# A change to a kernel

A Trainium2 kernel in raw Bass. Each change is traced through the code before it is run; then its result is given, and at the end why.

## The inputs

From the reference program:

~~~python
kernel_name = 'mk_gnn_ffn_d2_gnn_r16_2277e5'
~~~

The reference program's inputs, by name, type and shape:

~~~text
x: float32 [3125, 256]
src: int32 [100000]
dst: int32 [100000]
L0_gnn_W1: float32 [256, 256]
L0_gnn_a_src1: float32 [8, 32]
L0_gnn_a_dst1: float32 [8, 32]
L0_gnn_b1: float32 [256]
L0_gnn_W2: float32 [256, 256]
L0_gnn_a_src2: float32 [1, 256]
L0_gnn_a_dst2: float32 [1, 256]
L0_gnn_b2: float32 [256]
L0_ffn_gamma: float32 [256]
L0_ffn_beta: float32 [256]
L0_ffn_Wr: float32 [256, 8]
L0_ffn_br: float32 [8]
L0_ffn_W1: float32 [8, 256, 512]
L0_ffn_b1: float32 [8, 512]
L0_ffn_W2: float32 [8, 512, 256]
L0_ffn_b2: float32 [8, 256]
L1_gnn_Wq: float32 [256, 256]
L1_gnn_bq: float32 [256]
L1_gnn_Wk: float32 [256, 256]
L1_gnn_bk: float32 [256]
L1_gnn_Wv: float32 [256, 256]
L1_gnn_bv: float32 [256]
L1_gnn_Wp: float32 [256, 256]
L1_gnn_bp: float32 [256]
L1_gnn_ln_g: float32 [256]
L1_gnn_ln_b: float32 [256]
L1_gnn_W1: float32 [1024, 256]
L1_gnn_b1: float32 [1024]
L1_gnn_W2: float32 [256, 1024]
L1_gnn_b2: float32 [256]
L1_ffn_sW1: float32 [256, 256]
L1_ffn_sb1: float32 [256]
L1_ffn_sW2: float32 [256, 128]
L1_ffn_sb2: float32 [128]
L1_ffn_sW3: float32 [128, 256]
L1_ffn_sb3: float32 [256]
L1_ffn_eW1: float32 [4, 256, 128]
L1_ffn_eb1: float32 [4, 128]
L1_ffn_eW2: float32 [4, 128, 64]
L1_ffn_eb2: float32 [4, 64]
L1_ffn_eW3: float32 [4, 64, 256]
L1_ffn_eb3: float32 [4, 256]
L1_ffn_gW: float32 [256, 4]
L1_ffn_gb: float32 [4]
~~~

## The kernel

This version passes the check below. Parts that the changes do not touch are left out, as marked.

~~~python
from contextlib import ExitStack
import concourse.bass as bass
from concourse import mybir
P = 128
N = 3125
NT = -(-N // P)
NP = NT * P
LAST = N - (NT - 1) * P
F = 256
KF = F // P
HEADS = 8
E = 100000
EP = 125
EJ = E // EP
KEYS = 1024
CELLS = NP * NP
CH = 400
NCH = NP // CH
NB = NCH * NT
PAD = 16384000
STEPS = 1024
ST = 5
NL = NT // ST
TC = 5
TN = TC * P
TH = TN // 2
NTC = NT // TC
# ... lines 28 to 42 left out
class Core:
    def __init__(self, nc, ctx):
        self.nc, self.ctx, self.count, self.used = nc, ctx, 0, []
# ... lines 46 to 61 left out
    def sb(self, ctx, name, shape, dt=F32):
        self.count += 1
        return ctx.enter_context(self.nc.sbuf_tensor(f"{name}_{self.count}", shape, dt))
    def ps(self, ctx, name, shape, dt=F32):
        self.count += 1
        return ctx.enter_context(self.nc.psum_tensor(f"{name}_{self.count}", shape, dt))
# ... lines 68 to 76 left out
FREE_UNIT, FREE_SHIFT, FREE_MASK = 13 * BANK_PERIOD, 15, 255
SETS = 4
IN_TABLE = "made on the chip from 807 tiles and 200 blocks, never negative"
GROUP = 5
def merged(k):
    return k * (k + 1) // 2
def stage_front(core, a, g, g2, keys, count, tile):
# ... lines 84 to 90 stand in the diff
        part = core.sb(ctx, "parts", [P, 3, EJ + NT], I32)
        low = core.sb(ctx, "key_low", [P, EJ + NT])
        other = core.sb(ctx, "keys_other", [P, KEYS])
        row = core.sb(ctx, "row_number", [P, 4], I32)
        bit = core.sb(ctx, "row_bits", [P, TURNS + 1], I32)
        sign = core.sb(ctx, "row_signs", [P, TURNS + 1])
        diag = core.sb(ctx, "sign_diagonals", [P, TURNS, P])
        high = core.sb(ctx, "upper_keys", [P, 512])
        normed = g2.place[:, NT * (F + H):NT * (F + H) + 8 * F].rearrange("p (t f) -> p t f", f=F)
# ... lines 100 to 103 left out
        h = g2.place[:, 0:NT * (F + H)].rearrange("p (t f) -> p t f", f=F + H)
        ab = core.sb(ctx, "a_rows", [P, 4, F])
        wa = core.sb(ctx, "w_times_a", [P, KF, F])
        wd = core.sb(ctx, "w_dst", [P, KF, H])
        wd2 = core.sb(ctx, "w_dst_2", [P, KF, 1])
        es = core.sb(ctx, "es", [P, NT, H])
        pad = core.sb(ctx, "pad", [P, NT])
        top = core.sb(ctx, "top", [P, H])
        allm = core.sb(ctx, "greatest", [P, H])
        av = core.sb(ctx, "a_factor", [P, NT, H])
# ... lines 114 to 124 left out
        s_w, s_w2, s_wx, s_proj, s_h, s_far, s_top, s_all, s_bias, s_exp = (core.sem(n) for n in (
# ... lines 126 to 135 left out
        with nc.Block() as block:
            @block.sync
            def _(sp):
                sp.dma_start(g.wx[:, :, 0:F], a["L0_gnn_W1"].rearrange("(k p) n -> p k n", p=P)).then_inc(s_w, 16)
                for k, r in enumerate((a["L0_gnn_a_src1"], a["L0_gnn_a_dst1"])):
                    sp.dma_start(ab[:, k, :], r.rearrange("h d -> (h d)").partition_broadcast(P)).then_inc(s_w, 16)
# ... lines 142 to 145 left out
                for c in range(NTC):
                    first, whole = c * TC, TC if c < NTC - 1 else TC - 1
                    sp.dma_start(X[:, first:first + whole, :],
                                 a["x"][first * P:(first + whole) * P, :].rearrange("(t p) f -> p t f", p=P)).then_inc(s_x[c], 16)
                sp.dma_start(X[0:LAST, NT - 1, :], a["x"][(NT - 1) * P:N, :]).then_inc(s_x[NTC - 1], 16)
                sp.dma_start(g2.wx[:, :, 0:F], a["L0_gnn_W2"].rearrange("(k p) n -> p k n", p=P)).then_inc(s_w2, 16)
                for k, r in enumerate((a["L0_gnn_a_src2"], a["L0_gnn_a_dst2"])):
                    sp.dma_start(ab[:, 2 + k, :], r.rearrange("h d -> (h d)").partition_broadcast(P)).then_inc(s_w2, 16)
                sp.wait_ge(s_w, 48)
                sp.wait_ge(s_ids, 32)
                for c in range(NTC):
                    sp.wait_ge(s_x[c], 16 if c < NTC - 1 else 32)
                sp.wait_ge(s_w2, 48)
            @block.gpsimd
            def _(pool):
                nc.gpsimd.iota(row[:, 0:1], pattern=[[0, 1]], base=0, channel_multiplier=1).then_inc(s_num, 1)
# ... lines 162 to 167 stand in the diff
                nc.gpsimd.memset(pad[:, :], 0.0).then_inc(s_far, 1)
                pool.wait_ge(s_far, 1)
                nc.gpsimd.affine_select(out=pad[:, :], in_=pad[:, :], compare_op=ALU.is_ge, fill=-1e30, base=N - 1,
                                        pattern=[[-P, NT]], channel_multiplier=-1).then_inc(s_far, 1)
                nc.gpsimd.iota(count[:, :], pattern=[[1, STEPS]], base=0, channel_multiplier=0,
                               allow_small_or_imprecise_dtypes=True).then_inc(s_far, 1)
# ... lines 174 to 178 left out
            def _(act):
                def normalize(n):
                    for t in tiles_of(n):
                        nc.scalar.activation(normed[:, t % 8, :], X[:, t, :], ACT.Identity, scale=std[:, t:t + 1], bias=shift[:, t:t + 1]
                                             ).then_inc(s_norm, 1)
                def turn(n):
                    m = len(tiles_of(n)) * P
                    for k in range(KF):
                        act.wait_ge(s_flip, KF * n + k + 1)
                        nc.scalar.copy(XT[:, k, 4 * n * P:4 * n * P + m], flip[:, k, 0:m]).then_inc(s_turn, 1)
                def take_h(n):
                    for t in tiles_of(n):
                        act.wait_ge(s_proj, t + 1)
                        nc.scalar.copy(h[:, t, :], proj[:, t % 2, 0:F + H]).then_inc(s_h, 1)
                act.wait_ge(s_id, 2)
                act.wait_ge(s_sign, 1)
                for q in range(TURNS):
                    nc.scalar.activation(diag[:, q, :], ident[:, :], ACT.Copy, scale=sign[:, q:q + 1]).then_inc(s_diag, 1)
# ... lines 197 to 207 left out
                for q in range(TURNS):
# ... lines 209 to 213 left out
                    nc.scalar.copy(high[:, :], rows[:, 1, :]).then_inc(s_high, 1)
                    if q == 1:
                        act.wait_ge(s_bias, 1)
                        for j in range(H):
                            nc.scalar.activation(av[:, :, j], es[:, :, j], ACT.Exp, bias=bA[:, j:j + 1], scale=0.2).then_inc(s_exp, 1)
                            nc.scalar.activation(g.kap[:, :, j], es[:, :, j], ACT.Exp, bias=g.bias[:, j:j + 1], scale=0.8
                                                 ).then_inc(s_exp, 1)
# ... lines 221 to 264 left out
            def _(dve):
# ... lines 266 to 270 left out
                def greatest():
                    dve.wait_ge(s_h, NT)
                    dve.wait_ge(s_far, 2)
                    link(nc.vector.tensor_tensor(es[:, :, :], h[:, :, F:F + H], pad[:, :].unsqueeze(2).to_broadcast([P, NT, H]), ALU.add))
                    nc.vector.tensor_reduce(top[:, :], es[:, :, :].rearrange("p t h -> p h t"), AX.X, ALU.max).then_inc(s_top, 1)
                def biases():
                    dve.wait_ge(s_all, 1)
                    link(nc.vector.tensor_tensor(es[:, :, :], h[:, :, F:F + H], allm[:, :].unsqueeze(1).to_broadcast([P, NT, H]), ALU.min))
                    link(nc.vector.tensor_scalar(bA[:, :], allm[:, :], -0.2, BIAS_A, ALU.mult, ALU.add))
                    nc.vector.tensor_scalar(g.bias[:, :], allm[:, :], -0.8, BIAS_K, ALU.mult, ALU.add).then_inc(s_bias, 1)
                def second_src():
                    dve.wait_ge(s_w2, 48)
                    times_a(2, g2.wx, g2.wx[:, :, F], 1)
                def second_dst():
                    times_a(3, g2.wx, wd2[:, :, 0], 1)
                    link(nc.vector.tensor_copy(g2.wdb[:, :, :, :], wd2[:, :, :].unsqueeze(3).to_broadcast([P, KF, 1, P])))
                def messages(i):
                    dve.wait_ge(s_exp, 2 * H)
# ... lines 289 to 295 stand in the diff
                    elif q == 1:
                        biases()
                    elif q < 2 + H // 2:
                        messages(q - 2)
                def before_rows(q):
                    if q == 0:
# ... lines 302 to 309 left out
                link(nc.vector.tensor_scalar(row[:, 1:2], row[:, 0:1], 1, None, ALU.logical_shift_right))
                link(nc.vector.tensor_tensor(row[:, 2:3], row[:, 0:1], row[:, 1:2], ALU.bitwise_xor))
                for q in range(TURNS):
                    nc.vector.tensor_scalar(bit[:, q:q + 1], row[:, 2:3], q, 1, ALU.logical_shift_right, ALU.bitwise_and)
                link(nc.vector.tensor_scalar(bit[:, TURNS:TURNS + 1], row[:, 0:1], 1, None, ALU.bitwise_and))
                nc.vector.tensor_scalar(sign[:, :], bit[:, :], -2.0, 1.0, ALU.mult, ALU.add).then_inc(s_sign, 1)
                dve.wait_ge(s_w, 48)
                times_a(0, g.wx, g.wx[:, :, F:F + H], H)
                times_a(1, g.wx, wd[:, :, :], H)
                nc.vector.tensor_copy(g.wdb[:, :, :, :], wd[:, :, :].unsqueeze(3).to_broadcast([P, KF, H, P])).then_inc(s_wx, 1)
# ... lines 320 to 345 left out
                for k in range(1, MERGES + 1):
                    q = k - ROW_BITS - 1
                    for j in range(q, -1, -1):
                        b, out, m = (keys, other, 1 << j) if n % 2 else (other, keys, 1 << j)
                        if j == q:
                            before_columns(q)
                            for half in range(2):
                                dve.wait_ge(s_cols, 2 * q + half + 1)
                                dve.wait_ge(s_high, 3 * q + half + 1)
# ... lines 355 to 378 left out
def stage_steps(core, keys, count, tile, d_of, s_of, at_step, at_block, place):
    nc = core.nc
    G = KEYS // P
    H = STEPS // 2
# ... lines 383 to 471 left out
def stage_counts(core, d_of, s_of, at_step, at_block, place):
# ... lines 473 to 476 left out
    with ExitStack() as ctx:
# ... lines 478 to 485 left out
        acc = core.ps(ctx, "acc", [P, 8, 512])
        flat = acc[:, :, :].rearrange("p b n -> p (b n)")
        s_num, s_zero, s_hs, s_hd, s_step, s_free, s_copy, s_clr = (core.sem(n) for n in (
            "numbers_made", "zero_made", "src_hot", "dst_hot", "step_added", "bank_free", "block_copied", "dve"))
        s_out = [core.sem("group_stored") for _ in range(2)]
        with nc.Block() as block:
# ... lines 492 to 508 left out
            def _(act):
# ... lines 510 to 515 left out
                with act.Fori(0, NCH // 2) as i:
                    for v in range(2):
                        c = 2 * i + v
                        done = steps_until(c, 0)
                        for t in range(NT):
# ... lines 521 to 525 left out
                            nc.scalar.copy(out[:, m % 2, t % GROUP, :], acc[:, t % BANKS, 0:CH]).then_inc(s_copy, 1)
# ... lines 527 to 529 left out
                            nc.scalar.copy(acc[:, t % BANKS, 0:CH], zero[:, :]).then_inc(s_free, 1)
            @block.tensor
            def _(pe):
# ... lines 533 to 535 left out
                ins.then_inc(s_free, BANKS)
                nc.tensor.sem_inc(s_step, 2 * SET)
                with pe.Fori(0, STEPS // SET // SETS) as i:
                    for u in range(SETS):
# ... lines 540 to 545 left out
                        for m in range(SET):
                            g, s = m // TURN, m % TURN
                            if s == 0:
                                pe.wait_ge(s_free, (word[g] >> FREE_SHIFT) & FREE_MASK)
# ... lines 550 to 553 left out
            def _(dve):
# ... lines 555 to 557 left out
                nc.vector.tensor_copy(num4[:, :, :], num[:, 0:P].unsqueeze(2).to_broadcast([P, P, TURN])).then_inc(s_clr, 1)
                nc.vector.tensor_copy(num2[:, :, :], num[:, :].unsqueeze(2).to_broadcast([P, CH, TWO])).then_inc(s_clr, 1)
# ... lines 560 to 570 left out
def stage_edges(core, a, g, g2):
    with ExitStack() as ctx:
# ... lines 573 to 581 left out
        stage_counts(core, d_of, s_of, at_step, at_block, g2.place)
# ... lines 583 to 585 left out
def load_counts(core, sp, cbuf, s_c, s_used, per, start=0):
    nc, C = core.nc, core.C
    rows = C[0:CELLS, 0:1].rearrange("(l t p d) o -> l p t (d o)", t=ST, p=P, d=NP)
    def load(slot, part, cols):
        sp.dma_start(cbuf[:, slot, :, :], rows[part][:, :, cols]).then_inc(s_c[slot], 16)
    def round_of_two(i, parts):
        for m in parts:
            sp.wait_ge(s_used, i * 2 * per + (m + 1) * (per // NL) + start)
            n = m + 2
            load(n % 2, n % NL, bass.ds((2 * i + n // NL) * CH, CH))
    for n in range(2):
        load(n, n, slice(0, CH))
    with sp.Fori(0, NCH // 2 - 1) as i:
        round_of_two(i, range(2 * NL))
    round_of_two(NCH // 2 - 1, range(2 * NL - 2))
def wait_counts(eng, s_c, i, u, part):
    n = u * NL + part
    eng.wait_ge(s_c[n % 2], (i * NL + n // 2 + 1) * 16)
# ... lines 604 to 631 stand in the diff
         s_proj, s_h) = (
            core.sem(n) for n in (
                "bias_in", "constants_set", "relu_made", "maxima_made", "rows_made", "rho_raw", "rho_bounded", "w_made",
                "w_used", "acc_read", "inverted", "divided", "elu_part_made", "upper_made", "y_done", "bias_added", "last_done",
# ... lines 636 to 678 stand in the diff
            pool.wait_ge(s_inv, r + 1)
# ... lines 680 to 686 stand in the diff
        def divide(dve, r):
            dve.wait_ge(s_wide, (r + 1) * Q * 16)
# ... lines 689 to 713 stand in the diff
                ins = nc.tensor.matmul(slot(t), XT[:, k, t * P:(t + 1) * P], g2.wx[:, k, :], start=(k == 0), stop=(k == KF - 1))
            ins.then_inc(s_proj, 1)
# ... lines 716 to 736 stand in the diff
                sp.dma_start(bcol[:, :], b.rearrange("(k p) -> p k", p=P), allow_slow_non_contiguous=True).then_inc(s_b, 16)
                for T in range(ROUNDS * NT):
                    r, t = divmod(T, NT)
                    if T >= CR:
                        sp.wait_ge(s_w, (T - CR + 1) * W_T)
# ... lines 742 to 767 stand in the diff
            @block.scalar
# ... lines 769 to 846 stand in the diff
                last_elu(dve)
# ... lines 848 to 857 stand in the diff
    def __init__(self, core, ctx):
        self.wx = core.sb(ctx, "wx", [P, KF, F + 1])
        self.wdb = core.sb(ctx, "w_dst_columns", [P, KF, 1, P])
        place = core.sb(ctx, "weights_then_messages", [P, 24 * CH])
        self.place = place
        self.msg = place[:, 0:NT * (F + 1)].rearrange("p (t f) -> p t f", f=F + 1)
        self.elu = place[:, NT * (F + 1):NT * (F + 1) + 2 * TC * F].rearrange("p (s t f) -> p s t f", s=2, f=F)
class Routing:
    def __init__(self, core, ctx, a):
        self.gb = core.sb(ctx, "gamma_beta", [P, 2, KF])
        self.place = core.sb(ctx, "logits_values_ids", [P, 3 * NT * 8])
        self.logits, self.vals, ids = (self.place[:, i * NT * 8:(i + 1) * NT * 8].rearrange("p (t e) -> p t e", e=8) for i in range(3))
        self.ids = ids.bitcast(U32)
        self.wq = self.place[:, 0:KF * F].rearrange("p (k f) -> p k f", f=F)
        self.bq = self.place[:, KF * F:KF * F + KF]
# ... lines 873 to 876 left out
        self.before = core.sb(ctx, "lower_ones", [P, P], BF16)
        self.every = core.sb(ctx, "ones_16", [P, P], BF16)
        self.rows = core.nc.dram_tensor("normed_rows", (NP, F), F32, kind="Internal").ap()
def stage_gat_one_head(core, g, b, a, route):
    nc, XT, X, ident = core.nc, core.XT, core.X, core.ident
    WR = 6
    RAW_AT, ELU_AT, STATS_AT, NORM_AT, LOGITS_AT, TOP_AT, INDEX_AT = 4, 7, 9, 11, 21, 22, 23
    FLIP_AT, ROUTE_AT, ROW_AT, MESSAGES_AT = 8, 14, 18, 1
    NE = a["L0_ffn_Wr"].shape[1]
    msg, wdb = g.msg, g.wdb
    gb, L, vals, ids = route.gb, route.logits, route.vals, route.ids
    with ExitStack() as ctx:
        cbuf = core.sb(ctx, "counts", [P, NL, ST, TN])
        rho = core.sb(ctx, "rho", [P, 2, 2, TH])
        w = core.sb(ctx, "weights", [P, WR, TN])
        inv = core.sb(ctx, "inv", [P, TC])
        y, ey = g.elu[:, 0, :, :], g.elu[:, 1, :, :]
        kap = core.sb(ctx, "kappa", [P, NT])
        bias = core.sb(ctx, "bias_a_and_k", [P, 2])
# ... lines 896 to 899 left out
        av = core.sb(ctx, "a_factor", [P, NT])
# ... lines 901 to 909 left out
        acc = core.ps(ctx, "acc", [P, TC, 512])
        row = core.ps(ctx, "row", [P, 2, 512])
# ... lines 912 to 921 left out
        def make_row(i):
            for h in range(2):
                for k in range(KF):
                    ins = nc.tensor.matmul(row[:, h, 0:TH], wdb[:, k, 0, :], XT[:, k, i * TN + h * TH:i * TN + (h + 1) * TH],
                                           start=(k == 0), stop=(k == KF - 1))
            ins.then_inc(s_row, 1)
        def flip_group(pe, i, n):
# ... lines 929 to 931 left out
            if n and i < NTC:
                pe.wait_ge(s_exp, min(i + 2, NTC))
# ... lines 934 to 946 left out
        def elu_exp(act, i):
            for d in range(TC):
                act.wait_ge(s_raw, i * TC + d + 1)
                nc.scalar.activation(ey[:, d, :], y[:, d, :], ACT.Relu, scale=-1.0).then_inc(s_relu, 1)
            for d in range(TC):
                act.wait_ge(s_relu, i * TC + d + 1)
                nc.scalar.activation(ey[:, d, :], ey[:, d, :], ACT.Exp, scale=-1.0).then_inc(s_ey, 1)
# ... lines 954 to 956 left out
        def turn_rows(act, i):
            act.wait_ge(s_rt, 64)
            for n in range(3):
                act.wait_ge(s_flip, i * 3 + n + 1)
                for k, j, t, m in ((n, 0, 0, 4),) if n < 2 else ((0, 0, 4, 1), (1, 1, 4, 1)):
                    at = (i * TC + t) * P
                    nc.scalar.activation(XT[:, k, at:at + m * P], banks[n][:, j * P:(j + m) * P], ACT.Identity,
                                         scale=gb[:, 0, k:k + 1], bias=gb[:, 1, k:k + 1]).then_inc(s_xt, 1)
        def make_rho(act, i):
            act.wait_ge(s_row, i + 1)
            if i >= 2:
                act.wait_ge(s_w, (i - 1) * NT)
            nc.scalar.activation(rho[:, i % 2, :, :], row[:, :, 0:TH], ACT.Exp, bias=bias[:, 1:2], scale=-0.8).then_inc(s_exp, 1)
        def bound_rho(dve, i):
            dve.wait_ge(s_exp, i + 1)
            nc.vector.tensor_scalar(rho[:, i % 2, :, :], rho[:, i % 2, :, :], RHO_MAX, None, ALU.min).then_inc(s_rho, 1)
        def make_weights(dve, i, t):
# ... lines 974 to 980 left out
            if n >= WR:
                dve.wait_ge(s_used, n - WR + 1)
            nc.vector.scalar_tensor_tensor(out=w[:, n % WR, :], in0=rho[:, i % 2, :, :].rearrange("p h d -> p (h d)"),
                                           scalar=kap[:, t:t + 1], in1=cbuf[:, t // ST, t % ST, :],
                                           op0=ALU.max, op1=ALU.mult).then_inc(s_w, 1)
        def read_sums(dve, i):
            dve.wait_ge(s_used, (i + 1) * NT)
            nc.vector.reciprocal(inv[:, :], acc[:, :, F]).then_inc(s_inv, 1)
# ... lines 989 to 1033 left out
        def index(dve, i):
            for t in range(i * TC, (i + 1) * TC):
                dve.wait_ge(s_top, t + 1)
                nc.vector.max_index(ids[:, t, :], vals[:, t, :], L[:, t, :]).then_inc(s_index, 1)
# ... lines 1038 to 1178 left out
TILES = (2 * NP + 8 * (P - 1)) // P
# ... lines 1180 to 1185 left out
def stage_experts(core, a, arena, route, parked):
    nc, XT, X, ident, C = core.nc, core.XT, core.X, core.ident, core.C
# ... lines 1188 to 1193 left out
    BIAS = HM + F
    HD = 32
    place = XT[:, :, :].rearrange("p k n -> p (k n)")
# ... lines 1197 to 1202 left out
    msg = values_of(arena)
# ... lines 1204 to 1210 left out
    with ExitStack() as ctx:
        w1 = core.sb(ctx, "w_first", [P, NE * KF * HID])
        w2 = core.sb(ctx, "w_second", [P, NE * HM * F])
        bias = arena[:, 0:NE * BIAS].rearrange("p (e b) -> p e b", b=BIAS)
# ... lines 1215 to 1230 left out
        before, every, num, num16, parts, spare = route.before, route.every, route.num, route.num16, route.parts16, route.spare
        many = core.sb(ctx, "tiles_i", [P, 3, NE], I32)
        first = core.sb(ctx, "first_row", [P, 2, 5 + NE])
# ... lines 1234 to 1239 left out
        pos = core.sb(ctx, "row", [P, S2])
# ... lines 1241 to 1246 left out
        part = core.sb(ctx, "node_part", [P, 4, TILES])
        node = core.sb(ctx, "node_of_row", [P, TILES], U32)
        home = core.sb(ctx, "place_of_row", [P, TILES], U32)
# ... lines 1250 to 1279 left out
        with nc.Block() as block:
# ... lines 1281 to 1440 left out
            def _(act):
                act.wait_ge(s_pair, 1)
                nc.scalar.activation(pair[:, :, :], pair[:, :, :], ACT.Exp).then_inc(s_e, 1)
                def turn_rows(j):
# ... lines 1445 to 1447 left out
                    for k in range(KF):
                        ins = nc.scalar.activation(xt[:, j % 2, k, :], tp[:, j % 2, k * P:(k + 1) * P], ACT.Identity,
                                                   scale=gb[:, 0, k:k + 1], bias=gb[:, 1, k:k + 1])
# ... lines 1451 to 1463 left out
                def normalize(c):
# ... lines 1465 to 1467 left out
                    for j in range(TC):
                        nc.scalar.activation(normed[c % 3][:, j, :], X[:, c * TC + j, :], ACT.Identity, scale=std[:, c % 2, j:j + 1],
                                             bias=shift[:, c % 2, j:j + 1]).then_inc(s_norm, 1)
# ... lines 1471 to 1499 left out
            def _(dve):
# ... lines 1501 to 1534 left out
                for j in range(2):
                    half = slice(j * NT, (j + 1) * NT)
# ... lines 1537 to 1559 left out
                flat = bias[:, :, :].rearrange("p e b -> p (e b)")
# ... lines 1561 to 1633 left out
def stage_attention(core, a, kT, msg, tw, route):
    nc, XT = core.nc, core.XT
    D, Q = 32, 4
    ROUNDS = NCH * KF
    UNITS = ROUNDS * NT
    LAG, WR, XR, CR, SR = 3, 5, 4, 8, 3
    both_by_dve = (3, 7, 11, 15, 19, 23)
    PROJECT_AT, SUMS_AT, INVERT_AT, DIVIDE_AT = 14, 1, 8, 16
    PARTS = 64
    SPREAD = Q * CH // PARTS
# ... lines 1644 to 1654 left out
    with ExitStack() as ctx:
# ... lines 1656 to 1658 left out
        sums, den, num = rest[:, 0:2, :], rest[:, 2, :], rest[:, 3, :]
        spread = core.sb(ctx, "denominators_spread", [PARTS, SPREAD])
        den_dram = nc.dram_tensor("attention_sums", (2, ROUNDS, Q, CH), F32, kind="Internal").ap()
        cbuf = core.sb(ctx, "counts", [P, CR, CH])
        wq, bq = route.wq, route.bq
        ten = core.sb(ctx, "plus_minus_clip", [P, 2])
        acc = core.ps(ctx, "acc", [P, 2, 512])
        sc = core.ps(ctx, "scores", [P, SR, 2, 512])
        s_c = [core.sem("counts_in") for _ in range(CR)]
        s_ten, s_sc, s_read, s_ex, s_cl, s_w, s_used, s_free, s_low, s_inv, s_y = (core.sem(n) for n in (
            "clip_set", "pairs_made", "pairs_read", "bounded_exps_made", "exps_bounded", "w_made", "w_used",
            "acc_read", "sums_bounded", "inverted", "y_done"))
        s_raw, s_stack, s_spread, s_home, s_wide = (core.lasting_sem(n) for n in (
# ... lines 1672 to 1674 left out
        def columns(r):
            return slice(r // KF * CH, (r // KF + 1) * CH)
# ... lines 1677 to 1689 left out
        def score(pe, U):
# ... lines 1691 to 1695 left out
            for j in range(Q):
                part = slice(D * j, D * j + D)
# ... lines 1698 to 1909 left out
def stage_tail(core, tw, parked, out, arena):
    nc, XT, X, ident = core.nc, core.XT, core.X, core.ident
    NE, EL, RING, SLOTS = tw.experts, 8, 3, 3
# ... lines 1913 to 1915 left out
    PARTS = {("s", 1): KF}
# ... lines 1917 to 1939 left out
    with ExitStack() as ctx:
# ... lines 1941 to 1970 left out
        s_row = core.sem("row_of_ones")
# ... lines 1972 to 1977 left out
        def wait_misc(pe, n):
            if n >= 2:
                before = flips[n - 2]
# ... lines 1981 to 2013 left out
        def half(h):
            return slice(h * TH, (h + 1) * TH)
        def columns(c, h):
            return slice(c * TN + h * TH, c * TN + (h + 1) * TH)
# ... lines 2018 to 2196 left out
        with nc.Block() as block:
# ... lines 2198 to 2202 left out
            def _(sp):
# ... lines 2204 to 2209 left out
                for c in range(NTC):
                    sp.wait_ge(s_read, down_no[(NE - 1, c, TC - 1)] + 1)
                    whole = TC if c < LAST_C else TC - 1
                    first = c * TC
# ... lines 2214 to 2337 left out
def program(nc, a, out):
    with ExitStack() as ctx:
        core = Core(nc, ctx)
        core.X = core.sb(ctx, "x", [P, NT, F])
        core.XT = core.sb(ctx, "xt", [P, KF, NP])
        core.ident = core.sb(ctx, "identity", [P, P])
        core.C = nc.dram_tensor("edge_counts", (CELLS, 1), F32, kind="Internal").ap()
        with ExitStack() as c1:
            route = Routing(core, c1, a)
            with ExitStack() as c2:
                g2 = GatOneHead(core, c2)
# ... lines 2349 to 2372 left out
~~~

## The check

Each version is built for the chip and then run in the instruction-level simulator with its race detector on. The run must end, and the outputs must be finite and agree with the reference within bounds. A version can fail by a data race, a semaphore race, a deadlock, NaN or inf, wrong values, a read of memory that it has not written, or a refusal by the build. The simulator fills memory that was never written with NaN and refuses most reads of bytes that still belong to an earlier tile.

## Change 1, to the kernel above

~~~diff
--- before.py
+++ after.py
@@ -84,7 +84,7 @@
     nc, ident, X, XT = core.nc, core.ident, core.X, core.XT
     I32 = mybir.dt.int32
     TURNS = MERGES - ROW_BITS
-    H, R, D = HEADS, g.rep, F // HEADS
+    H, D = HEADS, F // HEADS
     NG = -(-NT // 4)
     with ExitStack() as ctx:
         ids = core.sb(ctx, "edge_ids", [P, 2, EJ + NT], I32)
@@ -162,6 +162,7 @@
                 for r in range(2):
                     nc.gpsimd.iota(ids[:, r, EJ:EJ + NT], pattern=[[1, NT]], base=0, channel_multiplier=NT).then_inc(s_num, 1)
                 nc.gpsimd.memset(ident[:, :], 0.0).then_inc(s_id, 1)
+                nc.gpsimd.memset(g.beyond, 0.0)
                 pool.wait_ge(s_id, 1)
                 nc.gpsimd.affine_select(out=ident[:, :], in_=ident[:, :], compare_op=ALU.not_equal, fill=1.0,
                                         base=0, pattern=[[-1, P]], channel_multiplier=1).then_inc(s_id, 1)
@@ -289,7 +290,7 @@
                     two = slice(2 * i, 2 * i + 2)
                     nc.vector.tensor_tensor(g.msg[:, :, two, 0:D], h[:, :, 2 * i * D:(2 * i + 2) * D].rearrange("p t (h d) -> p t h d", h=2),
                                             av[:, :, two].unsqueeze(3).to_broadcast([P, NT, 2, D]), ALU.mult)
-                    link(nc.vector.tensor_copy(g.msg[:, :, two, D:D + R], av[:, :, two].unsqueeze(3).to_broadcast([P, NT, 2, R])))
+                    link(nc.vector.tensor_copy(g.msg[:, :, two, D], av[:, :, two]))
                 def before_columns(q):
                     if q == 0:
                         greatest()
@@ -604,28 +605,30 @@
 def stage_gat_aggregate(core, g, b, H, g2):
     nc, XT = core.nc, core.XT
     D = F // H
-    Q = 4
-    CW = 2 * CH
-    ROUNDS = NP // CW * (H // Q)
+    Q, PARTS, CP = 2, 4, 391
+    CW = PARTS * CP
+    HALVES, GROUPS = 2, H // Q
+    ROUNDS = HALVES * GROUPS
     CR, WR = 4, 2
     ROW_AT, RHO_AT, BOUND_AT = (8, 10, 12, 14), (10, 12, 14, 16), 22
-    SUMS_AT, INVERT_AT, DIVIDE_AT, ELU_AT = 0, 6, 11, 13
-    SPREAD = CW * Q // P
-    EARLY, ELU_AFTER, SLOTS = (NP - CW) // P, 12, 4
-    msg, kap, bias, wdb = g.msg, g.kap, g.bias, g.wdb
+    SUMS_AT, INVERT_AT, DIVIDE_AT, ELU_AT = 1, 6, 11, 13
+    SPREAD_OVER = 92
+    SPREAD = CW * Q // SPREAD_OVER
+    EARLY, ELU_AFTER, SLOTS = CW // P, 10, 4
+    kap, bias, wdb = g.kap, g.bias, g.wdb
     rows = core.C[0:CELLS, 0:1].rearrange("(t p d) o -> t p (d o)", p=P, d=NP)
     with ExitStack() as ctx:
         cbuf = core.sb(ctx, "counts", [P, CR, CW])
         rho = core.sb(ctx, "rho", [P, 2, Q, CW])
         w = g2.place[:, 0:WR * Q * CW].rearrange("p (r q c) -> p r q c", q=Q, c=CW)
-        mx = g2.place[:, WR * Q * CW:WR * (Q + 2) * CW].rearrange("p (r q c) -> p r q c", q=2, c=CW)
-        sums = core.sb(ctx, "sums", [P, 2, CW])
+        mx = g2.place[:, WR * Q * CW:WR * (Q + 1) * CW].rearrange("p (r c) -> p r c", c=CW)
+        sums = core.sb(ctx, "sums", [P, PARTS, CP])
         den = core.sb(ctx, "denominators", [P, CW])
-        spread = core.sb(ctx, "denominators_spread", [P, SPREAD])
+        spread = core.sb(ctx, "denominators_spread", [SPREAD_OVER, SPREAD])
         y = core.sb(ctx, "y", [P, CW])
         den_dram = nc.dram_tensor("sums_of_weights", (2, ROUNDS, Q, CW), F32, kind="Internal").ap()
         bcol = core.sb(ctx, "bias_cols", [P, KF])
-        acc = core.ps(ctx, "acc", [P, 2, 2, 512])
+        acc = core.ps(ctx, "acc", [P, PARTS, 512])
         row = core.ps(ctx, "row", [P, 2, 2, 512])
         s_c = [core.sem("counts_in") for _ in range(CR)]
         (s_b, s_set, s_relu, s_mx, s_row, s_exp, s_rho, s_w, s_used, s_free, s_inv, s_div, s_elu, s_upper, s_y, s_biased, s_last,
@@ -636,43 +639,54 @@
                 "projected", "h_made"))
         s_raw, s_stack, s_spread, s_home, s_wide = (core.lasting_sem(n) for n in (
             "denominators_out", "numerators_stacked", "denominators_spread", "inverses_out", "inverses_in"))
-        W_T, MX_T, USED_T = 3, 2, 2
+        W_T, USED_T = 2, 2
         ey = den
         nkap = g.wx[:, 0, 0:NT * H].rearrange("p (t h) -> p t h", h=H)
-        def half(h):
-            return slice(h * CH, (h + 1) * CH)
+        def head(r, q):
+            return r % GROUPS * Q + q
         def columns(r):
-            return r // 2 * CW
-        def make_row(r, q):
+            return r // GROUPS * CW
+        def feature_half(r):
+            return r % GROUPS // 2
+        def home(r, q):
+            return D * (r % 2 * Q + q)
+        def message(t, j):
+            first = (t * H + j) * g.step
+            return g.flat[:, first:first + 64]
+        def in_parts(ap):
+            return ap.rearrange("p (m n) -> p m n", n=CP)
+        def make_row(r, m):
+            q, half = divmod(m, 2)
             for h in range(2):
-                first = columns(r) + h * CH
+                first = columns(r) + (2 * half + h) * CP
                 for k in range(KF):
-                    ins = nc.tensor.matmul(row[:, q % 2, h, 0:CH], wdb[:, k, r % 2 * Q + q, :], XT[:, k, first:first + CH],
+                    ins = nc.tensor.matmul(row[:, m % 2, h, 0:CP], wdb[:, k, head(r, q), :], XT[:, k, first:first + CP],
                                            start=(k == 0), stop=(k == KF - 1))
             ins.then_inc(s_row, 1)
-        def make_rho(r, q):
-            j = r % 2 * Q + q
-            nc.scalar.activation(rho[:, r % 2, q, :].rearrange("p (h n) -> p h n", h=2), row[:, q % 2, :, 0:CH], ACT.Exp,
-                                 bias=bias[:, j:j + 1], scale=-0.8).then_inc(s_exp, 1)
+        def make_rho(r, m):
+            q, half = divmod(m, 2)
+            j = head(r, q)
+            out = rho[:, r % 2, q, half * 2 * CP:(half + 1) * 2 * CP]
+            nc.scalar.activation(in_parts(out), row[:, m % 2, :, 0:CP], ACT.Exp, bias=bias[:, j:j + 1], scale=-0.8).then_inc(s_exp, 1)
         def bound_rho(r):
             nc.vector.tensor_scalar(rho[:, r % 2, :, :], rho[:, r % 2, :, :], RHO_MAX, None, ALU.min).then_inc(s_rho, 1)
         def copy_sums(act, r):
             if r:
                 act.wait_ge(s_raw, r * Q * 16)
                 act.wait_ge(s_stack, r * Q * 16)
-            for p in range(2):
-                act.wait_ge(s_used, ((r + 1) * NT - 1) * USED_T + p + 1)
-                nc.scalar.copy(sums[:, p, :].rearrange("p (h n) -> p h n", h=2), acc[:, p, :, 0:CH]).then_inc(s_free, 1)
+            for half in range(2):
+                act.wait_ge(s_used, ((r + 1) * NT - 1) * USED_T + half + 1)
+                nc.scalar.copy(sums[:, 2 * half:2 * half + 2, :], acc[:, 2 * half:2 * half + 2, 0:CP]).then_inc(s_free, 1)
         def spread_out(pool, r):
             pool.wait_ge(s_free, 2 * r + 2)
             for q in range(Q):
-                o = 64 * (q % 2) + D
-                pool.dma_start(den_dram[0, r, q:q + 1, :], sums[o:o + 1, q // 2, :]).then_inc(s_raw, 16)
-            if r:
-                pool.wait_ge(s_y, r)
+                o = 64 * q + D
+                pool.dma_start(den_dram[0, r, q:q + 1, :], sums[o:o + 1, :, :].rearrange("p m n -> p (m n)")).then_inc(s_raw, 16)
+            if r >= 2 and r % 2 == 0:
+                pool.wait_ge(s_y, r // 2)
             for q in range(Q):
-                o = 64 * (q % 2)
-                pool.dma_start(y[D * q:D * q + D, :], sums[o:o + D, q // 2, :]).then_inc(s_stack, 16)
+                pool.dma_start(y[home(r, q):home(r, q) + D, :], sums[64 * q:64 * q + D, :, :].rearrange("p m n -> p (m n)")
+                               ).then_inc(s_stack, 16)
             pool.wait_ge(s_raw, (r + 1) * Q * 16)
             pool.dma_start(spread[:, :], den_dram[0, r, :, :].rearrange("q (s n) -> (q s) n", n=SPREAD)).then_inc(s_spread, 16)
         def bring_home(pool, r):
@@ -680,7 +694,7 @@
             pool.dma_start(den_dram[1, r, :, :].rearrange("q (s n) -> (q s) n", n=SPREAD), spread[:, :]).then_inc(s_home, 16)
             pool.wait_ge(s_home, (r + 1) * 16)
             for q in range(Q):
-                pool.dma_start(den[D * q:D * q + D, :], den_dram[1, r, q, :].partition_broadcast(D)).then_inc(s_wide, 16)
+                pool.dma_start(den[home(r, q):home(r, q) + D, :], den_dram[1, r, q, :].partition_broadcast(D)).then_inc(s_wide, 16)
         def invert(dve, r):
             dve.wait_ge(s_spread, (r + 1) * 16)
             nc.vector.reciprocal(spread[:, :], spread[:, :]).then_inc(s_inv, 1)
@@ -689,25 +703,30 @@
             dve.wait_ge(s_stack, (r + 1) * Q * 16)
             nc.vector.tensor_tensor(y[:, :], y[:, :], den[:, :], ALU.mult).then_inc(s_div, 1)
         def elu_part(act, m, r):
+            group = r // 2
             if m == 0:
-                act.wait_ge(s_div, r + 1)
-                ins = nc.scalar.activation(y[:, :], y[:, :], ACT.Identity, bias=bcol[:, r % 2:r % 2 + 1])
+                act.wait_ge(s_div, group + 1)
+                ins = nc.scalar.activation(y[:, :], y[:, :], ACT.Identity, bias=bcol[:, feature_half(r):feature_half(r) + 1])
             elif m == 1:
-                act.wait_ge(s_elu, 3 * r + 1)
+                act.wait_ge(s_elu, 3 * group + 1)
                 ins = nc.scalar.activation(ey[:, :], y[:, :], ACT.Relu, scale=-1.0)
             else:
-                act.wait_ge(s_elu, 3 * r + 2)
+                act.wait_ge(s_elu, 3 * group + 2)
                 ins = nc.scalar.activation(ey[:, :], ey[:, :], ACT.Exp, scale=-1.0)
             ins.then_inc(s_elu, 1)
         def slot(t):
             return row[:, t % SLOTS // 2, t % 2, 0:F + 1]
+        def last_piece(i):
+            return slice(0, LAST_CUT) if i == 0 else slice(LAST_CUT, CW)
         def project(pe, t):
             if t == 0:
-                pe.wait_ge(s_y, ROUNDS - 2)
-                pe.wait_ge(s_exp, ROUNDS * Q)
+                pe.wait_ge(s_y, 2)
+                pe.wait_ge(s_exp, ROUNDS * PARTS)
             if t == EARLY:
-                pe.wait_ge(s_y, ROUNDS - 1)
+                pe.wait_ge(s_y, 3)
                 pe.wait_ge(s_last, 2)
+            if t == (CW + LAST_CUT) // P:
+                pe.wait_ge(s_last, 4)
             if t >= SLOTS:
                 pe.wait_ge(s_h, t - SLOTS + 1)
             for k in range(KF):
@@ -716,21 +735,28 @@
         def read_h(act, t):
             act.wait_ge(s_proj, t + 1)
             nc.scalar.copy(g2.msg[:, t, :], slot(t)).then_inc(s_h, 1)
+        LAST_CUT = 19 * P - CW
+        last_k = feature_half(ROUNDS - 1)
         def last_elu(dve):
-            r = ROUNDS - 1
-            out = XT[:, r % 2, columns(r):columns(r) + CW]
-            dve.wait_ge(s_div, ROUNDS)
-            nc.vector.tensor_scalar(y[:, :], y[:, :], bcol[:, r % 2:r % 2 + 1], None, ALU.add).then_inc(s_biased, 1)
-            dve.wait_ge(s_biased, 1)
-            nc.vector.tensor_scalar(out, y[:, :], 0.0, None, ALU.max).then_inc(s_last, 1)
-            dve.wait_ge(s_last, 1)
-            dve.wait_ge(s_elu, 3 * r + 2)
-            nc.vector.scalar_tensor_tensor(out=out, in0=ey[:, :], scalar=-1.0, in1=out, op0=ALU.add, op1=ALU.add).then_inc(s_last, 1)
-        def last_exp(act):
-            act.wait_ge(s_biased, 1)
-            nc.scalar.activation(ey[:, :], y[:, :], ACT.Relu, scale=-1.0).then_inc(s_elu, 1)
-            act.wait_ge(s_elu, 3 * ROUNDS - 2)
-            nc.scalar.activation(ey[:, :], ey[:, :], ACT.Exp, scale=-1.0).then_inc(s_elu, 1)
+            dve.wait_ge(s_div, GROUPS)
+            for i in range(2):
+                part = last_piece(i)
+                nc.vector.tensor_scalar(y[:, part], y[:, part], bcol[:, last_k:last_k + 1], None, ALU.add).then_inc(s_biased, 1)
+            for i in range(2):
+                part = last_piece(i)
+                out = XT[:, last_k, columns(ROUNDS - 1) + part.start:columns(ROUNDS - 1) + part.stop]
+                dve.wait_ge(s_biased, i + 1)
+                nc.vector.tensor_scalar(out, y[:, part], 0.0, None, ALU.max).then_inc(s_last, 1)
+                dve.wait_ge(s_last, 2 * i + 1)
+                dve.wait_ge(s_elu, 3 * (GROUPS - 1) + 2 * i + 2)
+                nc.vector.scalar_tensor_tensor(out=out, in0=ey[:, part], scalar=-1.0, in1=out, op0=ALU.add, op1=ALU.add).then_inc(s_last, 1)
+        def last_exp(act, i):
+            part = last_piece(i)
+            before = 3 * (GROUPS - 1) + 2 * i
+            act.wait_ge(s_biased, i + 1)
+            nc.scalar.activation(ey[:, part], y[:, part], ACT.Relu, scale=-1.0).then_inc(s_elu, 1)
+            act.wait_ge(s_elu, before + 1)
+            nc.scalar.activation(ey[:, part], ey[:, part], ACT.Exp, scale=-1.0).then_inc(s_elu, 1)
         with nc.Block() as block:
             @block.sync
             def _(sp):
@@ -742,26 +768,25 @@
                     sp.dma_start(cbuf[:, T % CR, :], rows[t][:, columns(r):columns(r) + CW]).then_inc(s_c[T % CR], 16)
             @block.tensor
             def _(pe):
-                for q in range(Q):
-                    if q >= 2:
-                        pe.wait_ge(s_exp, q - 1)
-                    make_row(0, q)
+                for m in range(PARTS):
+                    if m >= 2:
+                        pe.wait_ge(s_exp, m - 1)
+                    make_row(0, m)
                 for r in range(ROUNDS):
                     for t in range(NT):
                         T = r * NT + t
                         if t in ROW_AT and r + 1 < ROUNDS:
-                            q = ROW_AT.index(t)
-                            pe.wait_ge(s_exp, (r + 1) * Q + q - 1)
-                            make_row(r + 1, q)
-                        for p in range(2):
+                            m = ROW_AT.index(t)
+                            pe.wait_ge(s_exp, (r + 1) * PARTS + m - 1)
+                            make_row(r + 1, m)
+                        pe.wait_ge(s_w, (T + 1) * W_T)
+                        for half in range(2):
                             if t == 0 and r:
-                                pe.wait_ge(s_free, 2 * (r - 1) + p + 1)
-                            pe.wait_ge(s_w, T * W_T + 2 + p)
-                            for h in range(2):
-                                for o in range(2):
-                                    q = 2 * p + o
-                                    ins = nc.tensor.matmul(acc[64 * o:64 * o + 64, p, h, 0:CH], msg[:, t, r % 2 * Q + q, :],
-                                                           w[:, T % WR, q, half(h)], start=(t == 0), stop=(t == NT - 1))
+                                pe.wait_ge(s_free, 2 * (r - 1) + half + 1)
+                            for m in (2 * half, 2 * half + 1):
+                                for q in range(Q):
+                                    ins = nc.tensor.matmul(acc[64 * q:64 * q + 64, m, 0:CP], message(t, head(r, q)),
+                                                           w[:, T % WR, q, m * CP:(m + 1) * CP], start=(t == 0), stop=(t == NT - 1))
                             ins.then_inc(s_used, 1)
                 for t in range(NT):
                     project(pe, t)
@@ -769,78 +794,73 @@
             def _(act):
                 act.wait_ge(s_b, 16)
                 act.wait_ge(s_set, 1)
-                for q in range(Q):
-                    act.wait_ge(s_row, q + 1)
-                    make_rho(0, q)
+                for m in range(PARTS):
+                    act.wait_ge(s_row, m + 1)
+                    make_rho(0, m)
                 for r in range(ROUNDS):
                     act.wait_ge(s_rho, r + 1)
+                    j = head(r, 1)
                     for t in range(NT):
                         T = r * NT + t
                         if T >= WR:
                             act.wait_ge(s_w, (T - WR + 1) * W_T)
-                        for e in range(2):
-                            j = r % 2 * Q + 2 + e
-                            nc.scalar.activation(mx[:, T % WR, e, :], rho[:, r % 2, 2 + e, :], ACT.Relu, bias=nkap[:, t, j:j + 1]
-                                                 ).then_inc(s_relu, 1)
-                        for e in range(2):
-                            j = r % 2 * Q + 2 + e
-                            act.wait_ge(s_relu, T * MX_T + e + 1)
-                            nc.scalar.activation(mx[:, T % WR, e, :], mx[:, T % WR, e, :], ACT.Identity, bias=kap[:, t, j:j + 1]
-                                                 ).then_inc(s_mx, 1)
+                        nc.scalar.activation(mx[:, T % WR, :], rho[:, r % 2, 1, :], ACT.Relu, bias=nkap[:, t, j:j + 1]).then_inc(s_relu, 1)
+                        act.wait_ge(s_relu, T + 1)
+                        nc.scalar.activation(mx[:, T % WR, :], mx[:, T % WR, :], ACT.Identity, bias=kap[:, t, j:j + 1]).then_inc(s_mx, 1)
                         if r and t == SUMS_AT:
                             copy_sums(act, r - 1)
                         if t in RHO_AT and r + 1 < ROUNDS:
-                            q = RHO_AT.index(t)
+                            m = RHO_AT.index(t)
                             act.wait_ge(s_w, r * NT * W_T)
-                            act.wait_ge(s_row, (r + 1) * Q + q + 1)
-                            make_rho(r + 1, q)
-                        if r and 0 <= t - ELU_AT < 3:
+                            act.wait_ge(s_row, (r + 1) * PARTS + m + 1)
+                            make_rho(r + 1, m)
+                        if r and r % 2 == 0 and 0 <= t - ELU_AT < 3:
                             elu_part(act, t - ELU_AT, r - 1)
                 copy_sums(act, ROUNDS - 1)
                 for t in range(NT):
                     read_h(act, t)
                     if t == ELU_AFTER:
-                        last_exp(act)
+                        last_exp(act, 0)
+                        last_exp(act, 1)
             @block.gpsimd
             def _(pool):
                 for r in range(ROUNDS):
                     spread_out(pool, r)
                     bring_home(pool, r)
-                    if r == ROUNDS - 1:
-                        break
-                    pool.wait_ge(s_elu, 3 * r + 2)
+                    if r % 2 == 0 or r == ROUNDS - 1:
+                        continue
+                    group = r // 2
+                    first = columns(r)
+                    pool.wait_ge(s_elu, 3 * group + 2)
                     nc.gpsimd.tensor_scalar(y[:, :], y[:, :], 0.0, -1.0, ALU.max, ALU.add).then_inc(s_upper, 1)
-                    pool.wait_ge(s_upper, r + 1)
-                    pool.wait_ge(s_elu, 3 * r + 3)
-                    nc.gpsimd.tensor_tensor(XT[:, r % 2, columns(r):columns(r) + CW], y[:, :], ey[:, :], ALU.add).then_inc(s_y, 1)
-                pool.wait_ge(s_y, ROUNDS - 1)
+                    pool.wait_ge(s_upper, group + 1)
+                    pool.wait_ge(s_elu, 3 * group + 3)
+                    pool.wait_ge(s_row, min((r // GROUPS + 1) * GROUPS, ROUNDS) * PARTS)
+                    nc.gpsimd.tensor_tensor(XT[:, feature_half(r), first:first + CW], y[:, :], ey[:, :], ALU.add).then_inc(s_y, 1)
+                pool.wait_ge(s_y, GROUPS - 1)
             @block.vector
             def _(dve):
                 nc.vector.tensor_scalar(nkap[:, :, :], kap[:, :, :], -1.0, None, ALU.mult).then_inc(s_set, 1)
-                dve.wait_ge(s_exp, Q)
+                dve.wait_ge(s_exp, PARTS)
                 bound_rho(0)
                 for r in range(ROUNDS):
                     dve.wait_ge(s_rho, r + 1)
+                    j = head(r, 0)
                     for t in range(NT):
                         T = r * NT + t
                         dve.wait_ge(s_c[T % CR], (T // CR + 1) * 16)
-                        for q in range(2):
-                            j = r % 2 * Q + q
-                            if q == 0 and T >= WR:
-                                dve.wait_ge(s_used, (T - WR) * USED_T + 1)
-                            nc.vector.scalar_tensor_tensor(out=w[:, T % WR, q, :], in0=rho[:, r % 2, q, :], scalar=kap[:, t, j:j + 1],
-                                                           in1=cbuf[:, T % CR, :], op0=ALU.max, op1=ALU.mult).then_inc(s_w, 1)
                         if T >= WR:
-                            dve.wait_ge(s_used, (T - WR) * USED_T + 2)
-                        dve.wait_ge(s_mx, T * MX_T + 2)
-                        nc.vector.tensor_tensor(w[:, T % WR, 2:4, :], mx[:, T % WR, :, :],
-                                                cbuf[:, T % CR:T % CR + 1, :].to_broadcast([P, 2, CW]), ALU.mult).then_inc(s_w, 1)
+                            dve.wait_ge(s_used, (T - WR + 1) * USED_T)
+                        nc.vector.scalar_tensor_tensor(out=w[:, T % WR, 0, :], in0=rho[:, r % 2, 0, :], scalar=kap[:, t, j:j + 1],
+                                                       in1=cbuf[:, T % CR, :], op0=ALU.max, op1=ALU.mult).then_inc(s_w, 1)
+                        dve.wait_ge(s_mx, T + 1)
+                        nc.vector.tensor_tensor(w[:, T % WR, 1, :], mx[:, T % WR, :], cbuf[:, T % CR, :], ALU.mult).then_inc(s_w, 1)
                         if r and t == INVERT_AT:
                             invert(dve, r - 1)
-                        if r and t == DIVIDE_AT:
+                        if r and r % 2 == 0 and t == DIVIDE_AT:
                             divide(dve, r - 1)
                         if t == BOUND_AT and r + 1 < ROUNDS:
-                            dve.wait_ge(s_exp, (r + 2) * Q)
+                            dve.wait_ge(s_exp, (r + 2) * PARTS)
                             bound_rho(r + 1)
                 invert(dve, ROUNDS - 1)
                 divide(dve, ROUNDS - 1)
@@ -848,10 +868,12 @@
     core.stage_ends()
 class Gat:
     def __init__(self, core, ctx, H):
-        self.rep = F // H
         self.wx = core.sb(ctx, "wx", [P, KF, F + H])
         self.wdb = core.sb(ctx, "w_dst_columns", [P, KF, H, P])
-        self.msg = core.sb(ctx, "messages", [P, NT, H, 2 * self.rep])
+        self.step = F // H + 1
+        self.flat = core.sb(ctx, "messages", [P, NT * H * self.step + 64 - self.step])
+        self.beyond = self.flat[:, NT * H * self.step:]
+        self.msg = self.flat[:, 0:NT * H * self.step].rearrange("p (t h d) -> p t h d", h=H, d=self.step)
         self.kap = core.sb(ctx, "kappa", [P, NT, H])
         self.bias = core.sb(ctx, "bias_k", [P, H])
 class GatOneHead:
~~~

### Trace

1. The diff in order.
 - stage_front: `R` is dropped. A Pool memset of `g.beyond` is added with no increment. The denominator column becomes `g.msg[:, :, two, D]`.
 - stage_gat_aggregate constants: Q 4→2, CW 800→1564 (4 parts of 391), GROUPS 4, ROUNDS 8, W_T 3→2; SUMS_AT, EARLY and ELU_AFTER move.
 - Buffers: `w`, `mx`, `sums`, `spread`, `acc` are reshaped, and cbuf, rho, y and den resized.
 - Helpers: head, home, feature_half, message and in_parts are new. make_row and make_rho go by part m.
 - copy_sums, spread_out and bring_home are reindexed; divide and ELU run once per pair of rounds.
 - project and the last ELU: two pieces, s_last up to 4.
 - Engine loops: PE, ACT, Pool and DVE waits are renumbered. Pool gains a wait on s_row.
 - Gat: `flat` with step 33 replaces the 64-wide `msg`.

2. Message bytes. step = 33, so `msg` takes 25·8·33 = 6600 floats and `flat` 6600+64−33 = 6631. `message(t, j)` reads 64 from (8t+j)·33. The last one starts at 199·33 = 6567 and ends at 6631, in bounds. Are floats 6600..6630 written? `nc.gpsimd.memset(g.beyond, 0.0)` writes exactly those 31. Other messages overrun into the next head's 33 floats, written by `messages(i)` for all i (H//2 = 4 calls): columns 0:D by tensor_tensor, D by the copy. Output rows 33..63 of each half are surplus and never leave `sums`.

3. Is the memset ordered before PE reads it? It carries no increment, but Pool issues later incrementing work (`s_far`), and PE's read is in a later stage, after the stage with its own Block and Pool work ended. The Trainium skill warns that Pool instructions are not a barrier between cores; no Pool instruction reads these bytes, so that warning does not apply. The stage-ending lines are left out. DVE writes in stage_front touch floats below 6600 only.

4. Space. `messages` falls from 51200 to 26524 bytes. cbuf goes 12800→25024, rho 25600→25024, sums 6400→6256, den and y 3200→6256 each, spread 100→136: net +17652 against −24676. `place` has 9600 floats: w takes 6256 and mx ends at 2·3·1564 = 9384. PSUM: acc 4 banks and row 4 banks make 8.

5. Shapes. SPREAD = 1564·2/92 = 34, and 1564/34 = 46 exactly, so (q s) gives 92 rows. Sums rows are contiguous 4·391. home gives 0, 32 in even rounds and 64, 96 in odd ones, with head = r%4·2+q, so feature half 0 is rounds 0 and 1, and bcol matches. The new copy is [P,25,2] on both sides. Matmul outputs of 391 fp32 fit a bank.

6. Accumulation. acc bank m holds q=0 on partitions 0–63 and q=1 on 64–127. Does one `start` clear the other? The Trainium skill's PSUM page says the clear covers the bank times the written quadrants only, so the two groups are independent. Copying all 128 partitions reads only written rows.

7. acc handover. Round 1, t=0: PE waits s_free ≥ 1 for banks 0,1 and ≥ 2 for banks 2,3. copy_sums(0) waits s_used ≥ 49 and 50, the two halves of T=24. ACT reaches it after mx of T=26, which needs s_w ≥ 50, i.e. w of T=24. DVE makes that from s_used ≥ 46. No step needs PE at T=25, so SUMS_AT = 1 with WR = 2 does not close a cycle.

8. Weights ring. DVE at T waits s_used ≥ (T−1)·2, both halves of T−2. ACT rewrites mx[T%2] after s_w ≥ (T−1)·2, the mx reader of T−2. PE waits s_w ≥ (T+1)·2. cbuf reload: T=4 waits s_w ≥ 2, both readers of T=0. The column range ends at 3128 ≤ 3200. All balance.

9. rho and row. make_row(r+1,0) waits s_exp ≥ 4(r+1)−1, so part 2, the last user of that row pair, is read. m=3 at t=14 waits 4(r+1)+2, part 1, made by ACT at t=12. ACT at t=10 waits on the row made by PE at t=8. make_rho waits s_w ≥ 50r, freeing the other rho half. bound_rho at t=22 waits 4(r+2). Exact.

10. Pair of rounds, r=2 as middle. Pool r=1 gets s_free 4 at ACT t=1; DVE inverts at t=6 and divides at t=11 on s_wide 64 and s_stack 64; ACT ELU at t=13..15 waits s_div 1, s_elu 1, s_elu 2. Pool then waits s_elu 2 (y already read by Relu), s_elu 3 and s_row 16. Does s_row 16 come? Round 3's last row is issued in round 2 at t=14, and PE needs nothing from this Pool step, so it arrives.

11. Is XT overwritten under a reader? Group 0 writes columns 0..1563 after rows of rounds 0–3 are complete. Rounds 4–7 read from 1564 on. Group 2 (r=5) waits min(8,8)·4 = 32, all rows, reached in round 6. That wait is what makes the in-place write safe.

12. y and den reuse. spread_out(2) waits s_y ≥ 1 before writing y[0:64], which also covers ey (= den) before bring_home(2). An odd round writes partitions 64–127 with no reader in between. sums is rewritten only after s_raw and s_stack reach 32r, the totals through round r−1; no later DMA is issued before s_free, so the counts cannot be met by other ones. spread's refill follows s_home, waited earlier on Pool.

13. Ending. Divides: r=2, 4, 6 and the last, so s_div = 4 = GROUPS; s_y = 3. s_elu is 9 before the end; last_exp makes 10, 11, 12, 13 and last_elu waits 11 and 13. Both biases are issued before either wait on ACT, so last_exp(1) does not starve. ACT enters last_exp after read_h(10); PE can project t=11 with s_h 8 and stops at t=12 for s_last 2. No cycle.

14. project's reads. LAST_CUT = 868, assigned before any call uses it. t=0..11 end at 1536, inside columns of groups 0 and 1 (s_y 2). t=12..18 end at 2432 and need s_y 3 and s_last 2. t=19 = 2432/128 waits s_last 4. Exact.

15. Columns 3128..3199 are no longer rewritten. Tile 24 reads them. They are layer-1 XT, which the old rows also read to 3200, so they hold written data; only nodes ≥ 3125 are affected. Real nodes take no counts from padding rows: the edge identities seen give them self-loops only. Layer 2's handling of its maximum is left out; a bound that differs there cancels in the normalised sum apart from clamps.

16. g2.msg aliases w and mx. read_h(0) follows copy_sums(7), which waits s_used 400, so PE has read all w, and mx readers precede those. Row slots wait s_exp 32.

17. Left-out users of `R` or `g.rep` cannot be seen; every printed use has been replaced. The riskiest new access is Pool's in-place XT write while row matmuls of other heads still read the same columns, closed by `pool.wait_ge(s_row, min((r // GROUPS + 1) * GROUPS, ROUNDS) * PARTS)`. The next is the 64-wide message read past the last head, closed by the memset. No printed line gives a failure, so the forecast is that this version will pass.

Verdict before the run: it passes the check (chance of passing: 85 in 100).

### Result

The version passed the check. It also gave the right result on a Trainium2 chip.

## Why change 1 passed

A near version read memory that it had not written, or went out of bounds:

~~~text
RuntimeError: Attempt to read data for psum tensor acc_133 (id: 9) accessed memory that's potentially conflicting with
  - acc_115 (line 67, 
~~~

From that version to this one:

~~~diff
--- before.py
+++ after.py
@@ -163,4 +163,5 @@
                     nc.gpsimd.iota(ids[:, r, EJ:EJ + NT], pattern=[[1, NT]], base=0, channel_multiplier=NT).then_inc(s_num, 1)
                 nc.gpsimd.memset(ident[:, :], 0.0).then_inc(s_id, 1)
+                nc.gpsimd.memset(g.beyond, 0.0)
                 pool.wait_ge(s_id, 1)
                 nc.gpsimd.affine_select(out=ident[:, :], in_=ident[:, :], compare_op=ALU.not_equal, fill=1.0,
@@ -615,5 +616,5 @@
     SPREAD = CW * Q // SPREAD_OVER
     EARLY, ELU_AFTER, SLOTS = CW // P, 10, 4
-    msg, kap, bias, wdb = g.msg, g.kap, g.bias, g.wdb
+    kap, bias, wdb = g.kap, g.bias, g.wdb
     rows = core.C[0:CELLS, 0:1].rearrange("(t p d) o -> t p (d o)", p=P, d=NP)
     with ExitStack() as ctx:
@@ -650,4 +651,7 @@
         def home(r, q):
             return D * (r % 2 * Q + q)
+        def message(t, j):
+            first = (t * H + j) * g.step
+            return g.flat[:, first:first + 64]
         def in_parts(ap):
             return ap.rearrange("p (m n) -> p m n", n=CP)
@@ -782,5 +786,5 @@
                             for m in (2 * half, 2 * half + 1):
                                 for q in range(Q):
-                                    ins = nc.tensor.matmul(acc[64 * q:64 * q + D + 1, m, 0:CP], msg[:, t, head(r, q), :],
+                                    ins = nc.tensor.matmul(acc[64 * q:64 * q + 64, m, 0:CP], message(t, head(r, q)),
                                                            w[:, T % WR, q, m * CP:(m + 1) * CP], start=(t == 0), stop=(t == NT - 1))
                             ins.then_inc(s_used, 1)
@@ -867,5 +871,8 @@
         self.wx = core.sb(ctx, "wx", [P, KF, F + H])
         self.wdb = core.sb(ctx, "w_dst_columns", [P, KF, H, P])
-        self.msg = core.sb(ctx, "messages", [P, NT, H, F // H + 1])
+        self.step = F // H + 1
+        self.flat = core.sb(ctx, "messages", [P, NT * H * self.step + 64 - self.step])
+        self.beyond = self.flat[:, NT * H * self.step:]
+        self.msg = self.flat[:, 0:NT * H * self.step].rearrange("p (t h d) -> p t h d", h=H, d=self.step)
         self.kap = core.sb(ctx, "kappa", [P, NT, H])
         self.bias = core.sb(ctx, "bias_k", [P, H])
~~~

The easiest place to break was the PSUM evacuation. `copy_sums` reads `acc[:, 2 * half:2 * half + 2, 0:CP]`, all 128 partitions, so every partition must have been written in this stage. The line that ensures it is `acc[64 * q:64 * q + 64, m, 0:CP], message(t, head(r, q))`. With q = 0 and 1 it fills partitions 0–63 and 64–127 of each of the four parts.

The near version wrote `acc[64 * q:64 * q + D + 1, m, 0:CP]`. That is 33 rows per half, which leaves 33–63 and 97–127 (62 partitions) untouched. Its message names a read of `acc_133` that conflicts with `acc_115`, bytes still held by an earlier PSUM tensor. The reading instruction is not printed; it is likely this copy. The rule is the check's own: most reads of bytes that still belong to an earlier tile are refused.

Writing 64 rows needs 64 stationary columns although a message has 33. `message` therefore runs 31 floats into the next head's message. The last one starts at 199·33 = 6567 and ends at 6631, and `nc.gpsimd.memset(g.beyond, 0.0)` fills 6600–6630. The surplus sums are never used: `spread_out` takes only rows 0–31 and 32 of each half.

The trace in hindsight. The forecast was right. Step 6 decided it, with "Copying all 128 partitions reads only written rows", together with step 2's bounds for the 64-wide read. Step 17 ranked the `XT` write as riskiest and the message read next; the near run failed on the PSUM rows that step 6 had closed.



Step 3 rested on the left-out stage ending for the memset's order, step 15 on left-out handling of layer 2's maximum and of the padding edges, and step 17 on left-out users of `R` or `g.rep`. The pass settles these for the check, and the chip run, which gave the right result, settles the values there.

To carry over. When a change narrows a matmul's stationary operand, compare the output partitions it still writes with the partitions the evacuating copy reads. If the operand is widened past its data instead, check that the last over-read stays in the tensor and is initialised.
